# A change to a kernel

A Trainium2 kernel in Tile for eight cores. Each change is traced through the code before it is run; then its result is given, and at the end why.

## The inputs

From the reference program:

~~~python
kernel_name = 'mk_conv_attn_hybrid_d2_conv_nhwc256_5f5611'
~~~

The reference program's inputs, by name, type and shape, before any split over the cores:

~~~text
x: bfloat16 [8, 32, 32, 256]
L0_conv_Wq: bfloat16 [256, 256]
L0_conv_Wk: bfloat16 [256, 256]
L0_conv_Wv: bfloat16 [256, 256]
L0_conv_Wo: bfloat16 [256, 256]
L0_conv_ln_g: bfloat16 [32]
L0_conv_ln_b: bfloat16 [32]
L1_attn_Wk: bfloat16 [256, 256]
L1_attn_Wq: bfloat16 [256, 256]
L1_attn_Wv: bfloat16 [256, 256]
L1_ffn_Wr: bfloat16 [256, 8]
L1_ffn_br: bfloat16 [8]
L1_ffn_W1: bfloat16 [8, 256, 256]
L1_ffn_b1: bfloat16 [8, 256]
L1_ffn_g1: bfloat16 [8, 256]
L1_ffn_be1: bfloat16 [8, 256]
L1_ffn_m1: bfloat16 [8, 256]
L1_ffn_v1: bfloat16 [8, 256]
L1_ffn_W2: bfloat16 [8, 256, 256]
L1_ffn_b2: bfloat16 [8, 256]
L1_ffn_g2: bfloat16 [8, 256]
L1_ffn_be2: bfloat16 [8, 256]
L1_ffn_m2: bfloat16 [8, 256]
L1_ffn_v2: bfloat16 [8, 256]
L1_ffn_Wo: bfloat16 [8, 256, 256]
L1_ffn_bo: bfloat16 [8, 256]
~~~

## The kernel

This version passes the check below.

~~~python
import math
import numpy as np
import ml_dtypes
import concourse.bass as bass
from concourse import mybir
import concourse.libnrt as libnrt
BF = mybir.dt.bfloat16
F32 = mybir.dt.float32
U16 = mybir.dt.uint16
U32 = mybir.dt.uint32
ALU = mybir.AluOpType
ACT = mybir.ActivationFunctionType
AX = mybir.AxisListType
EN = mybir.EngineType
POOL = EN.Pool
GROUPS = [list(range(8))]
NH = 8
MW = 60 * 32
LAG = 6
ZW = 0
KINDS = "CBBCBACB"
LNEXP = "natural_log_exp_and_others"
def input_shard_spec():
    return {"x": (("core_a", "core_b", "hbm"), None, None, None)}
def _bf(a):
    return np.ascontiguousarray(a).astype(ml_dtypes.bfloat16)
def _tables():
    h = np.arange(NH, dtype=np.float64)
    gam = 1.0 - 2.0 ** (-2.0 - 5.0 * h / NH)
    jr = np.arange(4)[:, None, None, None]
    j2 = np.arange(32)[None, :, None, None]
    d1 = (np.arange(60) - 28)[None, None, :, None]
    i2 = np.arange(32)[None, None, None, :]
    dist = (np.abs(d1 - jr) + np.abs(i2 - j2)).reshape(128, MW)
    mask = gam[:, None, None] ** dist[None]
    half = 1.0 / 10000.0 ** np.linspace(0.0, 1.0, 16)
    ang = np.repeat(half, 2)
    i = np.arange(32)
    n = (i[:, None] + i[None, :]).reshape(1024)
    sin = np.sin(n[None, :] * ang[:, None])
    cos = np.cos(n[None, :] * ang[:, None])
    a1 = (gam[:, None, None] ** np.abs(i[:, None] - i[None, :])[None]).sum(-1)
    rs = (a1[:, :, None] * a1[:, None, :]).reshape(NH, 1024)
    qs = 32.0 ** -0.5 / np.sqrt(rs)
    qt = np.zeros((128, 2, 2, 1024))
    for hh in range(NH):
        p = slice(32 * (hh % 4), 32 * (hh % 4) + 32)
        qt[p, hh // 4, 0] = cos * qs[hh][None]
        qt[p, hh // 4, 1] = sin * qs[hh][None]
    kt = np.stack([np.tile(cos, (4, 1)), np.tile(sin, (4, 1))], 1)
    ident = np.eye(128)
    rot = np.zeros((128, 128))
    for m in range(64):
        rot[2 * m + 1, 2 * m] = -1.0
        rot[2 * m, 2 * m + 1] = 1.0
    blk = np.kron(np.eye(4), np.ones((32, 32)))
    cen = np.eye(128) - blk / 32.0
    caus = np.where(np.arange(128)[None, :] > np.arange(128)[:, None], -1.0e30, 0.0)
    cp = np.concatenate([ident, rot, cen, blk / 32.0, caus, np.ones((128, 128))], 1)
    g8 = np.kron(np.eye(16), np.ones((8, 8))) / 8.0
    return _bf(mask), _bf(qt), _bf(kt), _bf(cp), g8.astype(np.float32)
class _Engine:
    def __init__(self, plan, key, eng):
        self.plan, self.key, self.eng = plan, key, eng
    def __getattr__(self, name):
        fn = getattr(self.eng, name)
        if name in ("dma_start", "preload_act_table_set"):
            return fn
        def call(*a, **k):
            aps = [x for x in list(a[1:]) + [v for n, v in k.items() if n != "accum_out"] if hasattr(x, "tensor")]
            outs = [a[0]] + ([k["accum_out"]] if "accum_out" in k else [])
            self.plan.op(self.key, self.plan.cost(self.key, name, a, k, aps), outs, aps)
            return fn(*a, **k)
        return call
def _free(ap):
    n = 1
    for d in list(ap.shape)[1:]:
        n *= d
    return n
class _Plan:
    def __init__(self):
        self.clk = {e: 0.0 for e in "PADG"}
        self.wr, self.acc, self.rot = {}, {}, {}
        self.last = 0.0
    def cost(self, e, name, a, k, aps):
        n = max(_free(a[0]), max([_free(x) for x in aps if len(x.shape) > 1] + [0]) if e != "P" else 0)
        if e == "P":
            if name == "transpose":
                return 0.066
            n = _free(a[2])
            c = max(0.027, n / 1950.0)
            tp = k.get("tile_position")
            if tp is not None:
                par = 128.0 / max(a[1].shape[0] if a[1].shape[0] < 128 else a[1].shape[1], 32)
                c = c / par + 0.02
            return c
        psum = any("PSUM" in str(x.space) or "PS" == str(x.space)[-2:] for x in aps + [a[0]])
        if e == "A":
            c = 0.055 + n * 0.00083
            if any(n_ in k and hasattr(k[n_], "tensor") for n_ in ("bias", "scale")):
                c += 0.1
            return c
        if e == "G":
            return 0.04 + n * (0.002 if len(aps) > 1 else 0.001)
        two = a[0].dtype == BF or a[0].dtype == U16
        rate = 0.00104
        if two and not psum and name in ("tensor_tensor", "tensor_scalar", "tensor_copy") and all(x.dtype != F32 or _free(x) == 1 for x in aps):
            rate = 0.00052 if name == "tensor_tensor" else 0.00026
        return 0.068 + n * rate
    def op(self, e, c, outs, ins):
        t = self.clk[e]
        for x in list(outs) + list(ins):
            w = self.wr.get(x.tensor.name)
            if w is not None and x.tensor.name not in self.free:
                t = max(t, w[0] + (0.2 if w[1] != e else 0.0 if e == "P" else 0.06))
        f = t + c
        self.clk[e] = f
        for x in outs:
            self.wr[x.tensor.name] = (f, e)
        for x in list(outs) + list(ins):
            n = x.tensor.name
            self.acc[n] = max(self.acc.get(n, 0.0), f)
        self.last = max(self.last, f)
    free = ()
    def track(self, tag, bufs, tile):
        n = tile[:].tensor.name
        r = self.rot.setdefault(tag, [])
        if len(r) >= bufs:
            self.wr[n] = (self.acc.get(r[-bufs], 0.0), "X")
        r.append(n)
        return tile
    def slot(self, tag, bufs, k=0):
        r = self.rot.get(tag, [])
        return self.acc.get(r[-bufs + k], 0.0) + 0.2 if len(r) >= bufs - k and bufs > k else 0.0
    def at(self, tile):
        return self.wr.get(tile[:].tensor.name, (0.0, ""))[0] + 0.2
    def delay(self, tile, t):
        self.wr[tile[:].tensor.name] = (t, "X")
class _Stream:
    def __init__(self, gen, ok=None):
        self.gen, self.ok, self.ready, self.done = gen, ok, 0.0, False
def _run(pl, streams, until=None):
    for _ in range(5000):
        if until and until():
            return
        c = [s for s in streams if not s.done and (s.ok is None or s.ok())]
        if not c:
            return
        t = pl.clk["P"]
        s = next((s for s in c if s.ready <= t + 0.05), None) or min(c, key=lambda s: s.ready)
        pl.last = 0.0
        try:
            r = next(s.gen)
            if callable(r):
                s.ok, r = r, None
            s.ready = pl.last if r is None else r
        except StopIteration:
            s.done = True
    raise RuntimeError("no end")
def kernel(tc, ins, outs):
    nc = tc.nc
    pl = _Plan()
    te, se, ve, ge = (_Engine(pl, e, g) for e, g in zip("PADG", (nc.tensor, nc.scalar, nc.vector, nc.gpsimd)))
    out = outs[0].rearrange("b h w c -> b (h w) c")
    mask_d, qt_d, kt_d, cp_d, g8_d = _tables()
    mask_d = nc.inline_tensor(mask_d, name="c_mask")
    qt_d = nc.inline_tensor(qt_d, name="c_qt")
    kt_d = nc.inline_tensor(kt_d, name="c_kt")
    cp_d = nc.inline_tensor(cp_d, name="c_pack")
    g8_d = nc.inline_tensor(g8_d, name="c_g8")
    a2_dram = nc.dram_tensor("a2_scratch", (8, 256), BF)
    w_dram = [nc.dram_tensor("w_scratch%d" % i, (8, 512), BF) for i in range(2)]
    from contextlib import ExitStack
    with ExitStack() as st:
        cst = st.enter_context(tc.sbuf_pool(name="cst", bufs=1))
        wk = st.enter_context(tc.sbuf_pool(name="wk", bufs=2))
        sm = st.enter_context(tc.sbuf_pool(name="sm", bufs=2))
        msk_cm = ExitStack()
        msk = msk_cm.enter_context(tc.sbuf_pool(name="msk", bufs=1, side="right"))
        prb_cm = ExitStack()
        prb = prb_cm.enter_context(tc.sbuf_pool(name="prb", bufs=1, side="right"))
        pro_cm = ExitStack()
        pro = pro_cm.enter_context(tc.sbuf_pool(name="pro", bufs=1))
        sml = st.enter_context(tc.psum_pool(name="sml", bufs=2))
        ndp = st.enter_context(tc.psum_pool(name="ndp", bufs=2))
        big_cm = ExitStack()
        big = big_cm.enter_context(tc.psum_pool(name="big", bufs=2))
        st.enter_context(tc.manual_schedule(engines={EN.PE, EN.Activation, EN.DVE, EN.Pool}))
        def bigt(shape, dt=F32):
            return pl.track("big", 2, big.tile(shape, dt, name="bigt", tag="big"))
        def ndt(shape, dt=F32):
            return pl.track("ndt", 2, ndp.tile(shape, dt, name="ndt", tag="ndt"))
        def smlt(shape, dt=F32):
            return pl.track("sml", 2, sml.tile(shape, dt, name="smlt", tag="sml"))
        xd = ins["x"].rearrange("b h w c -> (b h w) c").rearrange("(t p) c -> p t c", p=128)
        x_sb = cst.tile([128, 8, 256], BF, name="x_sb")
        cp = cst.tile([128, 6, 128], BF, name="cp")
        cpd = cp_d[:].rearrange("p (a b) -> p a b", a=6)
        se.dma_start(out=cp[:, 0:2], in_=cpd[:, 0:2])
        for q in range(2):
            nc.sync.dma_start(out=x_sb[:, 4 * q:4 * q + 4], in_=xd[:, 4 * q:4 * q + 4])
        ident, rot, cen, blk, caus = (cp[:, i] for i in range(5))
        ones = cp[:, 5]
        def wload(name, eng):
            t = (cst if name == "L1_attn_Wv" else prb if name in ("L0_conv_Wo", "L1_attn_Wq", "L1_attn_Wk") else pro).tile([128, 2, 256], BF, name="ld_" + name)
            eng.dma_start(out=t[:], in_=ins[name].rearrange("(o p) i -> p o i", p=128))
            return t
        wk0 = wload("L0_conv_Wk", se)
        wq0 = wload("L0_conv_Wq", se)
        g8 = pro.tile([128, 128], F32, name="g8")
        ge.dma_start(out=g8[:], in_=g8_d[:])
        ktab = pro.tile([128, 2, 1024], BF, name="ktab")
        qtab = pro.tile([128, 2, 2, 1024], BF, name="qtab")
        mask = msk.tile([128, NH, MW], BF, name="mask")
        def tabs(t, d, c):
            nc.sync.dma_start(out=t[:, :, 512 * c:512 * c + 512], in_=d[:, :, 512 * c:512 * c + 512])
        def maskload(h):
            nc.sync.dma_start(out=mask[:, h:h + 2], in_=mask_d[h:h + 2].rearrange("h p c -> p h c"))
        tabs(ktab, kt_d, 0)
        tabs(qtab[:, 0], qt_d[:, 0], 0)
        wv0 = wload("L0_conv_Wv", se)
        se.dma_start(out=cp[:, 2:6], in_=cpd[:, 2:6])
        maskload(0)
        maskload(2)
        tabs(ktab, kt_d, 1)
        tabs(qtab[:, 1], qt_d[:, 1], 0)
        maskload(4)
        maskload(6)
        tabs(qtab[:, 0], qt_d[:, 0], 1)
        tabs(qtab[:, 1], qt_d[:, 1], 1)
        wo0 = wload("L0_conv_Wo", nc.sync)
        wq1 = wload("L1_attn_Wq", nc.sync)
        wk1 = wload("L1_attn_Wk", nc.sync)
        wv1 = wload("L1_attn_Wv", nc.sync)
        wr1 = cst.tile([128, 2, 8], BF, name="wr1")
        nc.sync.dma_start(out=wr1[:], in_=ins["L1_ffn_Wr"].rearrange("(o p) e -> p o e", p=128))
        lng = prb.tile([2, 32], BF, name="lng")
        ge.dma_start(out=lng[0:1], in_=ins["L0_conv_ln_g"].rearrange("(o p) -> o p", o=1))
        ge.dma_start(out=lng[1:2], in_=ins["L0_conv_ln_b"].rearrange("(o p) -> o p", o=1))
        br = prb.tile([128, 8], BF, name="br")
        ge.dma_start(out=br[:], in_=ins["L1_ffn_br"].rearrange("(o e) -> o e", o=1).broadcast_to([128, 8]))
        names = ["b1", "g1", "be1", "m1", "v1", "b2", "g2", "be2", "m2", "v2"]
        vec = prb.tile([16, 10, 128], BF, name="vec")
        for i, n in enumerate(names):
            ge.dma_start(out=vec[:, i], in_=ins["L1_ffn_" + n].rearrange("e (k h) -> (e k) h", k=2))
        bo = prb.tile([8, 256], BF, name="bo")
        ge.dma_start(out=bo[:], in_=ins["L1_ffn_bo"][:, :])
        W1 = cst.tile([128, 8, 2, 256], BF, name="W1")
        W2 = cst.tile([128, 8, 2, 256], BF, name="W2")
        W3 = cst.tile([128, 8, 2, 256], BF, name="W3")
        for t, n in ((W2, "W2"), (W3, "Wo"), (W1, "W1")):
            for q in range(2):
                nc.sync.dma_start(out=t[:, 4 * q:4 * q + 4], in_=ins["L1_ffn_" + n][4 * q:4 * q + 4].rearrange("e (o p) h -> p e o h", p=128))
        eps = cst.tile([128, 2], F32, name="eps")
        ve.memset(eps[:, 0:1], 1e-5)
        ve.memset(eps[:, 1:2], 1e-3)
        se.preload_act_table_set(LNEXP)
        def rsqrt(o, i, e, s=1.0):
            p = o.shape[0]
            t = sm.tile([p] + list(o.shape[1:]), F32, name="rs_t")
            se.activation(t[:], i, ACT.Ln, bias=eps[:p, e:e + 1], scale=s)
            se.activation(o, t[:], ACT.Exp, scale=-0.5)
        zer = cst.tile([128, 128], BF, name="zer")
        ve.memset(zer[:].bitcast(U32), 0)
        xT = []
        bst = sm.tile([128, 2, 2, 6], F32, name="bst")
        mv = sm.tile([128, 2, 2], F32, name="mv")
        for q in range(2):
            xt = ndt([128, 2, 512], BF)
            xT.append(xt)
            for kt in range(2):
                for t in range(4):
                    te.transpose(xt[:, kt, 128 * t:128 * t + 128], x_sb[:, 4 * q + t, 128 * kt:128 * kt + 128], ident)
            for kt in range(2):
                ve.bn_stats(bst[:, kt, q], xt[:, kt])
        wq_sb = pro.tile([128, 2, 2, 2, 128], BF, name="wq_sb")
        wk_sb = pro.tile([128, 2, 2, 2, 128], BF, name="wk_sb")
        IR = cp[:, 0:2].rearrange("p a b -> p (a b)")
        for src, dst in ((wk0, wk_sb), (wq0, wq_sb)):
            ps = bigt([128, 2, 2, 256])
            for kt in range(2):
                for o in range(2):
                    te.matmul(ps[:, kt, o], src[:, o, 128 * kt:128 * kt + 128], IR, start=True, stop=True)
            se.copy(dst[:].rearrange("p a b c d -> p (a b c d)"), ps[:].rearrange("p a b c -> p (a b c)"))
        wps = smlt([128, 512])
        def warm(n):
            for _ in range(n):
                te.matmul(wps[:], zer[:], x_sb[:, 0:2].rearrange("p a b -> p (a b)"), start=True, stop=True)
        for kt in range(2):
            ve.bn_aggr(mv[:, kt], bst[:, kt])
            ve.scalar_tensor_tensor(mv[:, kt, 1:2], mv[:, kt, 0:1], mv[:, kt, 0:1], mv[:, kt, 1:2], ALU.mult, ALU.add)
        warm(4)
        gps = smlt([128, 2, 2])
        te.matmul(gps[:].rearrange("p a b -> p (a b)"), g8[:], mv[:].rearrange("p a b -> p (a b)"), start=True, stop=True)
        warm(4)
        gv = sm.tile([128, 2], F32, name="gv")
        gst = sm.tile([128, 2, 2], F32, name="gst")
        ve.tensor_copy(gst[:], gps[:])
        for kt in range(2):
            ve.scalar_tensor_tensor(gv[:, kt:kt + 1], gst[:, kt, 0:1], gst[:, kt, 0:1], gst[:, kt, 1:2], ALU.mult, ALU.subtract)
        gr = sm.tile([128, 2], F32, name="gr")
        rsqrt(gr[:], gv[:], 0, -1.0)
        gnm = sm.tile([128, 2], F32, name="gnm")
        ve.scalar_tensor_tensor(gnm[:], gst[:, :, 0], -1.0, gr[:], ALU.mult, ALU.mult)
        xn = [[pro.tile([128, 512], BF, name="xn%d%d" % (kt, c)) for c in range(2)] for kt in range(2)]
        for c in range(2):
            se.activation(xn[0][c][:], xT[c][:, 0], ACT.Identity, bias=gnm[:, 0:1], scale=gr[:, 0:1])
            ve.tensor_scalar(xn[1][c][:], xT[c][:, 1], gr[:, 1:2], gnm[:, 1:2], ALU.mult, ALU.add)
        qp = cst.tile([128, 2, 1024], BF, name="qp")
        kp = cst.tile([128, 2, 2, 1024], BF, name="kp")
        par = cst.tile([128, 2], F32, name="par")
        for q in range(4):
            ge.memset(par[32 * q:32 * q + 32, 0:1], 1.0 - q % 2)
            ge.memset(par[32 * q:32 * q + 32, 1:2], q % 2)
        def qk_proj(dst, w, tab, hg, c, fast=False):
            cs = slice(512 * c, 512 * c + 512)
            pb, pa = smlt([128, 512]), smlt([128, 512])
            for v, ps in ((1, pb), (0, pa)):
                for kt in range(2):
                    te.matmul(ps[:], w[:, kt, hg, v], xn[kt][c][:], start=kt == 0, stop=kt == 1)
            rb = pro.tile([128, 512], BF, name="rb", bufs=2)
            se.copy(rb[:], pb[:])
            ta = pro.tile([128, 512], BF, name="ta", bufs=2)
            ve.tensor_tensor(ta[:], pa[:], tab[:, 0, cs], ALU.mult)
            (ve if fast else ge).tensor_tensor(rb[:], rb[:], tab[:, 1, cs], ALU.mult)
            if not fast:
                yield
            if dst is qp:
                ve.tensor_tensor(qp[:, hg, cs], ta[:], rb[:], ALU.add)
            else:
                ve.tensor_tensor(ta[:], ta[:], rb[:], ALU.add)
                if fast:
                    ve.tensor_scalar(kp[:, 0, hg, cs], ta[:], par[:, 0:1], None, ALU.mult)
                else:
                    se.activation(kp[:, 0, hg, cs], ta[:], ACT.Copy, scale=par[:, 0:1])
                ve.tensor_scalar(kp[:, 1, hg, cs], ta[:], par[:, 1:2], None, ALU.mult)
        v_sb = cst.tile([128, 8, 256], BF, name="v_sb")
        def v_proj(j):
            ps = smlt([128, 2, 256])
            for u in range(2):
                for kt in range(2):
                    te.matmul(ps[:, u], xn[kt][j // 2][:, 128 * (2 * (j % 2) + u):128 * (2 * (j % 2) + u) + 128], wv_sb[:, kt], start=kt == 0, stop=kt == 1)
            se.copy(v_sb[:, 2 * j:2 * j + 2].rearrange("p a b -> p (a b)"), ps[:].rearrange("p a b -> p (a b)"))
        for _ in qk_proj(kp, wk_sb, ktab, 0, 0, True):
            pass
        for _ in qk_proj(qp, wq_sb, qtab[:, 0], 0, 0, True):
            pass
        wv_sb = pro.tile([128, 2, 256], BF, name="wv_sb")
        ps = smlt([128, 2, 2, 128])
        for kt in range(2):
            for o in range(2):
                te.matmul(ps[:, kt, o], wv0[:, o, 128 * kt:128 * kt + 128], cen, start=True, stop=True)
        se.copy(wv_sb[:].rearrange("p a b -> p (a b)"), ps[:].rearrange("p a b c -> p (a b c)"))
        for j in range(2):
            v_proj(j)
        have = {("k", 0, 0), ("q", 0, 0), ("v", 0), ("v", 1)}
        def proj():
            v_proj(2)
            have.add(("v", 2))
            for kind, hg, c in (("k", 0, 1), ("v", 3, 0), ("k", 1, 0), ("q", 1, 0), ("k", 1, 1), ("q", 0, 1), ("q", 1, 1)):
                if kind == "v":
                    v_proj(3)
                    have.add(("v", 3))
                    yield from prep_a()
                else:
                    yield from qk_proj(*((kp, wk_sb, ktab) if kind == "k" else (qp, wq_sb, qtab[:, hg])), hg, c)
                    have.add((kind, hg, c))
                yield
        lgb = cst.tile([128, 2], F32, name="lgb")
        woT = cst.tile([128, 2, 256], BF, name="woT")
        wqkT = prb.tile([128, 2, 2, 256], BF, name="wqkT")
        wqk = cst.tile([128, 2, 256], BF, name="wqk")
        brf = cst.tile([128, 8], F32, name="brf")
        a1 = cst.tile([128, 16], F32, name="a1")
        c1 = cst.tile([128, 16], F32, name="c1")
        nc2 = cst.tile([128, 16], F32, name="nc2")
        cw = cst.tile([8, 256], BF, name="cw")
        a2b = prb.tile([128, 8, 256], BF, name="a2b")
        aff = prb.tile([16, 4, 128], F32, name="aff")
        tv = prb.tile([16, 4, 128], F32, name="tv")
        idf = prb.tile([16, 16], F32, name="idf")
        a2bf = prb.tile([16, 128], BF, name="a2bf")
        prepped, basics = [], []
        def prep_a():
            V = {n: vec[:, i] for i, n in enumerate(names)}
            ge.tensor_copy(idf[:], cp[:16, 0, :16])
            for l in range(2):
                s = str(l + 1)
                rsqrt(tv[:, 2 * l], V["v" + s], 1)
                ge.tensor_tensor(tv[:, 2 * l + 1], V["b" + s], V["m" + s], ALU.subtract)
                yield
            for l in range(2):
                s = str(l + 1)
                ge.tensor_tensor(aff[:, 2 * l], tv[:, 2 * l], V["g" + s], ALU.mult)
                ge.tensor_tensor(tv[:, 2 * l + 1], tv[:, 2 * l + 1], aff[:, 2 * l], ALU.mult)
                ge.tensor_tensor(aff[:, 2 * l + 1], tv[:, 2 * l + 1], V["be" + s], ALU.add)
                yield
            ge.tensor_copy(a2bf[:], aff[:, 2])
            nc.sync.dma_start(out=a2_dram[:, :].rearrange("e (k h) -> (e k) h", k=2), in_=a2bf[:])
            nc.sync.dma_start(out=a2b[:].rearrange("p a b -> p (a b)"), in_=a2_dram[:, :].rearrange("e k -> (e k)").rearrange("(o n) -> o n", o=1).broadcast_to([128, 2048]))
            pl.delay(a2b, pl.last + 5.0)
            prepped.append(1)
        def prep():
            lrep = prb.tile([2, 4, 32], BF, name="lrep")
            ve.tensor_copy(lrep[:], lng[:].unsqueeze(1).broadcast_to([2, 4, 32]))
            ps = smlt([128, 2])
            te.matmul(ps[:], lrep[:].rearrange("p a b -> p (a b)"), cp[:2, 0, 0:2], start=True, stop=True)
            ve.tensor_copy(lgb[:], ps[:])
            ve.tensor_copy(brf[:], br[:])
            ps = smlt([128, 2, 2, 128])
            for o in range(2):
                for i in range(2):
                    te.matmul(ps[:, i, o], wo0[:, o, 128 * i:128 * i + 128], ident, start=True, stop=True)
            ve.tensor_copy(woT[:].rearrange("p a b -> p (a b)"), ps[:].rearrange("p a b c -> p (a b c)"))
            yield
            for n, src in enumerate((wq1, wk1)):
                ps = smlt([128, 2, 2, 128])
                for o in range(2):
                    for i in range(2):
                        te.matmul(ps[:, i, o], src[:, o, 128 * i:128 * i + 128], ident, start=True, stop=True)
                ve.tensor_copy(wqkT[:, n].rearrange("p a b -> p (a b)"), ps[:].rearrange("p a b c -> p (a b c)"))
                yield
            ps = smlt([128, 2, 256])
            for ct in range(2):
                for ht in range(2):
                    te.matmul(ps[:, ct], wqkT[:, 0, ht, 128 * ct:128 * ct + 128], wqkT[:, 1, ht], start=ht == 0, stop=ht == 1)
            ve.tensor_scalar(wqk[:].rearrange("p a b -> p (a b)"), ps[:].rearrange("p a b -> p (a b)"), 1.0 / 16.0, None, ALU.mult)
            yield
            basics.append(1)
            ps = smlt([128, 4, 16])
            for v in range(4):
                te.transpose(ps[:, v], aff[:, v], idf[:])
            ve.tensor_copy(a1[:], ps[:, 0])
            ve.tensor_copy(c1[:], ps[:, 1])
            ve.tensor_scalar(nc2[:], ps[:, 3], -1.0, None, ALU.mult)
            yield
            c2d = prb.tile([128, 8, 17], BF, name="c2d")
            ge.memset(c2d[:], 0.0)
            for k in range(2):
                ge.tensor_scalar(c2d[:, :, 8 * k], nc2[:].rearrange("p (e k) -> p e k", k=2)[:, :, k], -1.0, None, ALU.mult)
            ps = smlt([8, 256])
            cf = c2d[:].rearrange("p a b -> p (a b)")
            for e in range(8):
                for k in range(2):
                    te.matmul(ps[:], cf[:, 8 * (2 * e + k):8 * (2 * e + k) + 8], W3[:, e, k], start=(e == 0 and k == 0), stop=(e == 7 and k == 1))
                if e % 2:
                    yield
            ve.tensor_tensor(cw[:], ps[:], bo[:], ALU.add)
            yield
        GT = [None] * 4
        pl.free = {kp[:].tensor.name, qp[:].tensor.name, v_sb[:].tensor.name}
        units = [(iq, hg, jt) for iq in range(4) for hg in range(2) for jt in range(8)]
        nun = len(units)
        ret_at = [0]
        def ret_ok():
            if ret_at[0] >= nun:
                return True
            iq, hg, jt = units[ret_at[0]]
            return {("k", hg, jt // 4), ("q", hg, iq // 2), ("v", jt // 2)} <= have
        def retention():
            pas, nd, todo, mult, absq = {}, {}, [], [], []
            def tail(iq, hg):
                ndx = nd.pop((iq, hg))
                num, den = ndx[:, 0], ndx[:, 1]
                if hg == 0:
                    GT[iq] = wk.tile([128, 2, 256], BF, name="gt", bufs=3), []
                gt, ready = GT[iq]
                nb = gt[:, hg]
                se.copy(nb, num)
                dc = wk.tile([128, 256], BF, name="dc", bufs=1)
                ve.tensor_scalar(dc[:], den, 1.0, 50000.0, ALU.max, ALU.min)
                yield
                sq = wk.tile([128, 2, 256], BF, name="sq", bufs=1)
                ve.tensor_tensor(sq[:, 0], nb, nb, ALU.mult)
                ve.scalar_tensor_tensor(sq[:, 1], dc[:], 1.0e-5, dc[:], ALU.mult, ALU.mult)
                yield
                vps = smlt([128, 256])
                te.matmul(vps[:], blk, sq[:, 0], start=True, stop=False)
                te.matmul(vps[:], blk, sq[:, 1], start=False, stop=True)
                lt = wk.tile([128, 256], BF, name="lt", bufs=1)
                lf = wk.tile([128, 256], F32, name="lf", bufs=1)
                se.activation(lf[:], vps[:], ACT.Ln)
                se.activation(lt[:], lf[:], ACT.Exp, scale=-0.5)
                yield
                ve.tensor_tensor(nb, nb, lt[:], ALU.mult)
                yield
                if hg:
                    pl.clk["A"] += 2.6
                    se.activation(gt[:], gt[:], ACT.Gelu, bias=lgb[:, 1:2], scale=lgb[:, 0:1])
                    se.preload_act_table_set(LNEXP)
                    ready.append(1)
            def step_tail():
                while todo:
                    try:
                        next(todo[0])
                        return
                    except StopIteration:
                        todo.pop(0)
            for idx in range(nun + LAG):
                old = idx - LAG
                if idx < nun:
                    iq, hg, jt = units[idx]
                    S = bigt([128, 4, 256])
                    for h in (0, 2, 1, 3):
                        r = 64 * (h // 2)
                        te.matmul(S[:, h], kp[r:r + 64, h % 2, hg, 128 * jt:128 * jt + 128], qp[r:r + 64, hg, 256 * iq:256 * iq + 256], start=True, stop=True, tile_position=(r, 0))
                if old >= 0:
                    oiq, ohg, ojt = units[old]
                    if ojt == 0:
                        nd[oiq, ohg] = ndt([128, 2, 256])
                        te.matmul(nd[oiq, ohg][:].rearrange("p a b -> p (a b)"), zer[:], qp[:, 0, 0:512], start=True, stop=False)
                    ndx = nd[oiq, ohg]
                    P, A = pas.pop(old)
                    for h in range(4):
                        hh = 4 * ohg + h
                        te.matmul(ndx[32 * h:32 * h + 32, 0], v_sb[:, ojt, 32 * hh:32 * hh + 32], P[:, h], start=False, stop=False, tile_position=(0, 32 * h))
                    for h in range(4):
                        te.matmul(ndx[32 * h:32 * h + 32, 1], ones[:, 0:32], A[:, h], start=False, stop=ojt == 7, tile_position=(0, 32 * h))
                gate = 0.0
                new = []
                if idx < nun:
                    gate = pl.slot("big", 2)
                    o = (8 * iq - 4 * jt + 28) * 32
                    P = pl.track("P", LAG + 2, msk.tile([128, 4, 256], BF, name="P", bufs=LAG + 2))
                    M = mask[:, 4 * hg:4 * hg + 4, o:o + 256]
                    ca, cd, cg = (pl.clk[e] for e in "ADG")
                    if cg <= ca + 0.9:
                        kind = "C"
                    elif cd + 0.8 < ca:
                        kind = "A"
                    else:
                        kind = "B"
                    if kind == "A":
                        ve.tensor_tensor(P[:], S[:], M, ALU.mult)
                    else:
                        Sb = pl.track("Sb", 4, msk.tile([128, 4, 256], BF, name="Sb", bufs=4))
                        se.copy(Sb[:], S[:])
                        if kind == "C":
                            ge.tensor_tensor(P[:], Sb[:], M, ALU.mult)
                        else:
                            new.append((P, Sb, M))
                    pas[idx] = [P, None]
                    absq.append((idx, idx + (4 if kind == "C" else 3 if kind == "A" else 2)))
                for P, Sb, M in mult:
                    ve.tensor_tensor(P[:], Sb[:], M, ALU.mult)
                mult = new
                for ent in [e for e in absq if e[1] <= idx]:
                    absq.remove(ent)
                    A = pl.track("A", LAG, msk.tile([128, 4, 256], BF, name="A", bufs=LAG))
                    P = pas[ent[0]][0]
                    pas[ent[0]][1] = A
                    ve.tensor_scalar(A[:].rearrange("p a b -> p (a b)").bitcast(U16), P[:].rearrange("p a b -> p (a b)").bitcast(U16), 0x7FFF, None, ALU.bitwise_and)
                if old >= 0 and ojt == 7:
                    todo.append(tail(oiq, ohg))
                step_tail()
                nx = idx + 1 - LAG
                if 0 <= nx < nun:
                    gate = max(gate, pl.at(pas[nx][1]) - 0.3)
                ret_at[0] = idx + 1
                yield gate
            while todo:
                step_tail()
                yield
        yT = cst.tile([128, 2, 1024], BF, name="yT")
        v1 = cst.tile([128, 8, 256], BF, name="v1")
        def layernorm(src, yb, x):
            bs = sm.tile([128, 2, 6], F32, name="ln_bs" + x, bufs=1)
            m = sm.tile([128, 2, 2], F32, name="ln_mv" + x, bufs=1)
            for t in range(2):
                ve.bn_stats(bs[:, t], src[:, t])
            for t in range(2):
                ve.bn_aggr(m[:, t], bs[:, t])
            yield
            r = sm.tile([128, 2], F32, name="ln_r" + x, bufs=1)
            l = sm.tile([128, 2], F32, name="ln_l" + x, bufs=1)
            se.activation(l[:], m[:, :, 1], ACT.Ln, bias=eps[:, 0:1])
            se.activation(r[:], l[:], ACT.Exp, scale=-0.5)
            yield
            for t in range(2):
                ve.tensor_scalar(yb[:, t], src[:, t], m[:, t, 0:1], r[:, t:t + 1], ALU.subtract, ALU.mult)
        T2 = [None, None]
        Y2 = [None, None]
        WB = [None, None]
        WT = [None, None]
        def transposed(src, dst):
            ps = smlt([128, 2, 256], BF)
            for t in range(2):
                for k in range(2):
                    te.transpose(ps[:, k, 128 * t:128 * t + 128], src[:, t, 128 * k:128 * k + 128], ident)
            se.copy(dst, ps[:])
        yv = [0]
        chained = [0]
        def chain(iq):
            ih, x = iq // 2, str(iq % 2)
            q2 = slice(2 * (iq % 2), 2 * (iq % 2) + 2)
            gt = GT[iq][0]
            if iq % 2 == 0:
                T2[ih] = ch.tile([128, 4, 256], F32, name="t2", bufs=2)
                Y2[ih] = ch.tile([128, 2, 512], BF, name="y2T", bufs=2)
            t2, y2T = T2[ih][:, q2], Y2[ih]
            t1 = ch.tile([128, 2, 256], F32, name="t1" + x)
            ps = smlt([128, 2, 256])
            for t in range(2):
                for k in range(2):
                    te.matmul(ps[:, t], gt[:, k, 128 * t:128 * t + 128], woT[:, k], start=k == 0, stop=k == 1)
            ve.tensor_tensor(t1[:], ps[:], x_sb[:, 2 * iq:2 * iq + 2], ALU.add)
            yield
            y = ch.tile([128, 2, 256], BF, name="y" + x)
            yield from layernorm(t1, y, x)
            yield
            transposed(y, yT[:, :, 256 * iq:256 * iq + 256])
            yield
            G = ch.tile([128, 2, 256], BF, name="G" + x)
            ps = smlt([128, 2, 256])
            for m in range(2):
                for k in range(2):
                    te.matmul(ps[:, m], wqk[:, k, 128 * m:128 * m + 128], yT[:, k, 256 * iq:256 * iq + 256], start=k == 0, stop=k == 1)
            se.copy(G[:], ps[:])
            ps = smlt([128, 2, 256])
            for u in range(2):
                t = 2 * iq + u
                for k in range(2):
                    te.matmul(ps[:, u], yT[:, k, 128 * t:128 * t + 128], wv1[:, k], start=k == 0, stop=k == 1)
            se.copy(v1[:, 2 * iq:2 * iq + 2], ps[:])
            while yv[0] < iq:
                yield lambda: yv[0] >= iq
            yv[0] = iq + 1
            yield
            pes, pTs, ris = {}, {}, {}
            def scores(t):
                n = 128 * (2 * iq + t + 1)
                cs = [(c, min(512, n - c)) for c in range(0, n, 512)]
                pss = []
                mx = sm.tile([128, 2], F32, name="mx" + x)
                for ci, (c, w) in enumerate(cs):
                    ps = smlt([128, 512])
                    pss.append(ps)
                    last = c + w == n
                    for k in range(2):
                        te.matmul(ps[:, :w], G[:, k, 128 * t:128 * t + 128], yT[:, k, c:c + w], start=k == 0, stop=(k == 1 and not last))
                    if last:
                        te.matmul(ps[:, w - 128:w], ident, caus, start=False, stop=True)
                    ve.tensor_reduce(mx[:, ci:ci + 1], ps[:, :w], AX.X, ALU.max, negate=True)
                if len(cs) > 1:
                    ve.tensor_tensor(mx[:, 0:1], mx[:, 0:1], mx[:, 1:2], ALU.min)
                pe = ch.tile([128, 1024], BF, name="pe" + x)
                rsum = sm.tile([128, 2], F32, name="rsum" + x)
                for ci, (c, w) in enumerate(cs):
                    se.activation(pe[:, c:c + w], pss[ci][:, :w], ACT.Exp, bias=mx[:, 0:1], accum_out=rsum[:, ci:ci + 1])
                if len(cs) > 1:
                    ve.tensor_tensor(rsum[:, 0:1], rsum[:, 0:1], rsum[:, 1:2], ALU.add)
                ri = sm.tile([128, 1], F32, name="ri" + x)
                ve.reciprocal(ri[:], rsum[:, 0:1])
                pes[t], ris[t] = pe, ri
            def turn(t):
                n = 2 * iq + t + 1
                pt = smlt([128, 8, 128], BF)
                for s in range(n):
                    te.transpose(pt[:, s], pes[t][:, 128 * s:128 * s + 128], ident)
                pTs[t] = ch.tile([128, 8, 128], BF, name="pT" + x)
                (se.copy if ih else ve.tensor_copy)(pTs[t][:, :n], pt[:, :n])
            def weigh(t):
                n = 2 * iq + t + 1
                po = smlt([128, 256])
                for s in range(n):
                    te.matmul(po[:], pTs[t][:, s], v1[:, s], start=s == 0, stop=s == n - 1)
                ve.scalar_tensor_tensor(t2[:, t], po[:], ris[t][:], t1[:, t], ALU.mult, ALU.add)
            scores(0)
            yield
            turn(0)
            yield
            scores(1)
            weigh(0)
            yield
            turn(1)
            yield
            weigh(1)
            yield
            y2 = ch.tile([128, 2, 256], BF, name="y" + x)
            yield from layernorm(t2, y2, x)
            yield
            transposed(y2, y2T[:, :, 256 * (iq % 2):256 * (iq % 2) + 256])
            chained[0] = iq + 1
            yield
        def router(ih):
            ps = smlt([128, 4, 8])
            for t in range(4):
                for k in range(2):
                    te.matmul(ps[:, t], Y2[ih][:, k, 128 * t:128 * t + 128], wr1[:, k], start=k == 0, stop=k == 1)
            lg = sm.tile([128, 32], F32, name="lg")
            ve.tensor_scalar(lg[:], ps[:].rearrange("p a b -> p (a b)"), 0.125, None, ALU.mult)
            la = cst.tile([128, 8, 32], F32, name="la%d" % ih)
            with tc.collective(replica_groups=GROUPS, shared_outs=[la[:]], sems=1) as cc:
                inc = cc.remote_dma_broadcast_einops(la[:], lg[:], remote_sem=cc.sems[0], repeat="R p f -> S p R f")
                cc.wait_inc(cc.sems[0], inc, acquire=[la[:]])
            pl.delay(la, pl.last + 4.0)
            yield pl.last + 4.0
            ls = sm.tile([128, 4, 8], F32, name="ls")
            ve.tensor_reduce(ls[:].rearrange("p a b -> p (a b)"), la[:].rearrange("p r f -> p f r"), AX.X, ALU.add)
            ve.tensor_tensor(ls[:], ls[:], brf[:].unsqueeze(1).broadcast_to([128, 4, 8]), ALU.add)
            m4 = sm.tile([128, 4], F32, name="m4")
            ve.tensor_reduce(m4[:], ls[:], AX.X, ALU.max)
            ve.tensor_tensor(ls[:], ls[:], m4[:].unsqueeze(2).broadcast_to([128, 4, 8]), ALU.subtract)
            se.activation(ls[:], ls[:], ACT.Exp)
            yield
            ve.tensor_reduce(m4[:], ls[:], AX.X, ALU.add)
            ve.reciprocal(m4[:], m4[:])
            wb = sm.tile([128, 4, 8], BF, name="wb")
            ve.tensor_tensor(wb[:], ls[:], m4[:].unsqueeze(2).broadcast_to([128, 4, 8]), ALU.mult)
            yield
            ps = smlt([8, 512], BF)
            for t in range(4):
                te.transpose(ps[:, 128 * t:128 * t + 128], wb[:, t], ident)
            wT = sm.tile([8, 512], BF, name="wT")
            WT[ih] = wT
            ve.tensor_copy(wT[:], ps[:])
            nc.sync.dma_start(out=w_dram[ih][:, :], in_=wT[:])
            wbc = ch.tile([128, 8, 512], BF, name="wbc", bufs=1)
            WB[ih] = wbc
            pl.delay(wbc, pl.last + 5.5)
            nc.sync.dma_start(out=wbc[:].rearrange("p a b -> p (a b)"), in_=w_dram[ih][:, :].rearrange("e t -> (e t)").rearrange("(o n) -> o n", o=1).broadcast_to([128, 4096]))
            yield
        def send(ob, o0, nt):
            evp = ev[:, :, o0 % 4:o0 % 4 + nt]
            with tc.collective(replica_groups=GROUPS, shared_outs=[evp], sems=1, stream="gather", alternate_barrier_sems=True) as cc:
                total = 0
                for arm in tc.SwitchCoreId([POOL]):
                    r = arm.logical % 8
                    if r:
                        dst = libnrt.logical_to_physical_core_id(arm.logical - r, arm.node_id_4)
                        d = libnrt.PhysicalAddress.from_phys(dst)
                        m = libnrt.get_dma_mask_from_physical(arm.pa.phys, dst)
                        if arm < 8:
                            total += bin(m).count("1")
                        cc.remote_dma(evp[:, r], ob, remote_sem=cc.sems[0], pid=d.pnc, routing_id=d.rid, dma_engine_mask=m)
                    else:
                        cc.wait_entry_barrier(synchronizes=[evp])
                for arm in tc.SwitchCoreId([POOL]):
                    if arm.logical % 8 == 0:
                        cc.wait_inc(cc.sems[0], total, acquire=[evp])
            for r in range(8):
                (nc.sync if r % 2 else se).dma_start(out=out[r, 128 * o0:128 * (o0 + nt)].rearrange("(t p) c -> p t c", p=128), in_=evp[:, r] if r else ob)
        H1 = {}
        late = [None, None]
        folded = [0]
        fpool = [None]
        def fold():
            for e in range(8):
                for k in range(2):
                    ge.tensor_tensor(W2[:, e, k], W2[:, e, k], a2b[:, e], ALU.mult)
                    folded[0] += 1
                    yield pl.clk["P"] + 0.7
        def fpt(shape):
            if fpool[0] is None:
                return smlt(shape)
            return pl.track("fpt", 4, fpool[0].tile(shape, F32, name="fpt", tag="fpt"))
        def fgate(k=0):
            return pl.slot("sml", 2, k) if fpool[0] is None else pl.slot("fpt", 4, k)
        def ffn(ih, lead, nb):
            h2 = late[ih].tile([128, 8, 2, 512], BF, name="h2")
            for i in range(8 + lead):
                if i < 8:
                    e = i
                    H1[e] = pl.track("h1%d" % ih, nb, late[ih].tile([128, 2, 512], BF, name="h1", bufs=nb))
                    for m in range(2):
                        ps = fpt([128, 512])
                        for k in range(2):
                            te.matmul(ps[:], W1[:, e, k, 128 * m:128 * m + 128], Y2[ih][:, k], start=k == 0, stop=k == 1)
                        c = 2 * e + m
                        se.activation(H1[e][:, m], ps[:], ACT.Relu, bias=c1[:, c:c + 1], scale=a1[:, c:c + 1])
                        yield fgate()
                if i < lead:
                    continue
                e = i - lead
                yield lambda: WB[ih] is not None
                yield max(fgate(), pl.at(H1[e]), pl.at(WB[ih]) - 0.5)
                while folded[0] < 2 * e + 2:
                    next(folding.gen)
                for m in range(2):
                    ps = fpt([128, 512])
                    for k in range(2):
                        te.matmul(ps[:], W2[:, e, k, 128 * m:128 * m + 128], H1[e][:, k], start=k == 0, stop=k == 1)
                    c = 2 * e + m
                    ve.scalar_tensor_tensor(h2[:, e, m], ps[:], nc2[:, c:c + 1], WB[ih][:, e], ALU.max, ALU.mult)
                    yield fgate()
            yield lambda: len(late) == 3
            ob = late[2].tile([128, 4, 256], BF, name="ob", bufs=2)
            for t in range(4):
                ps = fpt([128, 256])
                for e in range(8):
                    for k in range(2):
                        te.matmul(ps[:], h2[:, e, k, 128 * t:128 * t + 128], W3[:, e, k], start=(e == 0 and k == 0), stop=False)
                    if e == 3:
                        yield pl.clk["P"]
                te.matmul(ps[:], WT[ih][:, 128 * t:128 * t + 128], cw[:], start=False, stop=True)
                ve.tensor_tensor(ob[:, t], ps[:], T2[ih][:, t], ALU.add)
                yield fgate()
                if ih and t % 2:
                    send(ob[:, t - 1:t + 1], 4 * ih + t - 1, 2)
            if not ih:
                send(ob[:], 0, 4)
        def seq(*fs):
            for f in fs:
                yield from f
        def lazy(f, i):
            yield from f(i)
        ret = _Stream(retention(), ret_ok)
        pro_s = _Stream(proj())
        prep_s = _Stream(prep())
        folding = _Stream(fold(), lambda: prep_s.done)
        _run(pl, [pro_s, ret], lambda: pro_s.done)
        pro_cm.close()
        ch = st.enter_context(tc.sbuf_pool(name="ch", bufs=1, reuse_waits="tile"))
        def chains(iq):
            yield lambda: basics and GT[iq] is not None and GT[iq][1] and chained[0] >= iq - 1
            yield pl.clk["A"]
            yield from chain(iq)
        cs = [_Stream(chains(iq)) for iq in range(4)]
        rs = [_Stream(router(ih), lambda ih=ih: chained[0] >= 2 * ih + 2) for ih in range(2)]
        f0 = _Stream(ffn(0, 3, 4), lambda: chained[0] >= 2)
        _run(pl, [prep_s, folding] + cs + [ret], lambda: prep_s.done and folding.done)
        prb_cm.close()
        late[0] = st.enter_context(tc.sbuf_pool(name="late0", bufs=1, reuse_waits="tile"))
        _run(pl, rs[:1] + cs + [ret, f0], lambda: ret.done)
        msk_cm.close()
        big_cm.close()
        lt_ = st.enter_context(tc.sbuf_pool(name="late1", bufs=1, side="right", reuse_waits="tile"))
        late[1] = lt_
        late.append(lt_)
        ev = lt_.tile([128, 8, 4, 256], BF, name="ev")
        fpool[0] = st.enter_context(tc.psum_pool(name="fp", bufs=4, reuse_waits="tile"))
        ge.memset(ev[:].rearrange("p a b c -> p (a b c)").bitcast(U32), 0)
        f1 = _Stream(ffn(1, 8, 8), lambda: chained[0] >= 4 and f0.done)
        _run(pl, rs + cs + [f0, f1])
~~~

## The check

Each version is built for the chip and then run in the instruction-level simulator with its race detector on. The run must end, and the outputs must be finite and agree with the reference within bounds. A version can fail by a data race, a semaphore race, a deadlock, NaN or inf, wrong values, a read of memory that it has not written, or a refusal by the build. The simulator fills memory that was never written with NaN and refuses most reads of bytes that still belong to an earlier tile. Tile gives a tile its slot at its first write; tiles of one tag take their slots in the order in which the code first writes them, while other ready work may be reordered; a deadlock over slots is found when the kernel is built.

## Change 1, to the kernel above

~~~diff
--- before.py
+++ after.py
@@ -224,6 +224,12 @@
         maskload(2)
         tabs(ktab, kt_d, 1)
         tabs(qtab[:, 1], qt_d[:, 1], 0)
+        names = ["b1", "g1", "be1", "m1", "v1", "b2", "g2", "be2", "m2", "v2"]
+        vec = prb.tile([16, 10, 128], BF, name="vec")
+        for i, n in enumerate(names):
+            nc.sync.dma_start(out=vec[:, i], in_=ins["L1_ffn_" + n].rearrange("e (k h) -> (e k) h", k=2))
+        bo = prb.tile([8, 256], BF, name="bo")
+        nc.sync.dma_start(out=bo[:], in_=ins["L1_ffn_bo"][:, :])
         maskload(4)
         maskload(6)
         tabs(qtab[:, 0], qt_d[:, 0], 1)
@@ -239,12 +245,6 @@
         ge.dma_start(out=lng[1:2], in_=ins["L0_conv_ln_b"].rearrange("(o p) -> o p", o=1))
         br = prb.tile([128, 8], BF, name="br")
         ge.dma_start(out=br[:], in_=ins["L1_ffn_br"].rearrange("(o e) -> o e", o=1).broadcast_to([128, 8]))
-        names = ["b1", "g1", "be1", "m1", "v1", "b2", "g2", "be2", "m2", "v2"]
-        vec = prb.tile([16, 10, 128], BF, name="vec")
-        for i, n in enumerate(names):
-            ge.dma_start(out=vec[:, i], in_=ins["L1_ffn_" + n].rearrange("e (k h) -> (e k) h", k=2))
-        bo = prb.tile([8, 256], BF, name="bo")
-        ge.dma_start(out=bo[:], in_=ins["L1_ffn_bo"][:, :])
         W1 = cst.tile([128, 8, 2, 256], BF, name="W1")
         W2 = cst.tile([128, 8, 2, 256], BF, name="W2")
         W3 = cst.tile([128, 8, 2, 256], BF, name="W3")
@@ -361,10 +361,11 @@
                 if kind == "v":
                     v_proj(3)
                     have.add(("v", 3))
-                    yield from prep_a()
                 else:
                     yield from qk_proj(*((kp, wk_sb, ktab) if kind == "k" else (qp, wq_sb, qtab[:, hg])), hg, c)
                     have.add((kind, hg, c))
+                    if (kind, hg, c) == ("k", 1, 1):
+                        yield from prep_a()
                 yield
         lgb = cst.tile([128, 2], F32, name="lgb")
         woT = cst.tile([128, 2, 256], BF, name="woT")
@@ -427,6 +428,7 @@
             ve.tensor_scalar(wqk[:].rearrange("p a b -> p (a b)"), ps[:].rearrange("p a b -> p (a b)"), 1.0 / 16.0, None, ALU.mult)
             yield
             basics.append(1)
+            yield lambda: prepped
             ps = smlt([128, 4, 16])
             for v in range(4):
                 te.transpose(ps[:, v], aff[:, v], idf[:])
@@ -435,9 +437,9 @@
             ve.tensor_scalar(nc2[:], ps[:, 3], -1.0, None, ALU.mult)
             yield
             c2d = prb.tile([128, 8, 17], BF, name="c2d")
-            ge.memset(c2d[:], 0.0)
+            ve.memset(c2d[:], 0.0)
             for k in range(2):
-                ge.tensor_scalar(c2d[:, :, 8 * k], nc2[:].rearrange("p (e k) -> p e k", k=2)[:, :, k], -1.0, None, ALU.mult)
+                ve.tensor_scalar(c2d[:, :, 8 * k], nc2[:].rearrange("p (e k) -> p e k", k=2)[:, :, k], -1.0, None, ALU.mult)
             ps = smlt([8, 256])
             cf = c2d[:].rearrange("p a b -> p (a b)")
             for e in range(8):
@@ -456,6 +458,8 @@
             if ret_at[0] >= nun:
                 return True
             iq, hg, jt = units[ret_at[0]]
+            if ret_at[0] >= 14 and not basics:
+                return False
             return {("k", hg, jt // 4), ("q", hg, iq // 2), ("v", jt // 2)} <= have
         def retention():
             pas, nd, todo, mult, absq = {}, {}, [], [], []
@@ -806,9 +810,9 @@
             yield from f(i)
         ret = _Stream(retention(), ret_ok)
         pro_s = _Stream(proj())
-        prep_s = _Stream(prep())
+        prep_s = _Stream(prep(), lambda: ("q", 1, 0) in have)
         folding = _Stream(fold(), lambda: prep_s.done)
-        _run(pl, [pro_s, ret], lambda: pro_s.done)
+        _run(pl, [pro_s, prep_s, ret], lambda: pro_s.done)
         pro_cm.close()
         ch = st.enter_context(tc.sbuf_pool(name="ch", bufs=1, reuse_waits="tile"))
         def chains(iq):
~~~

### Trace

1. The diff, hunk by hunk.
 - Hunks 1 and 2: the ten `vec` loads and the `bo` load move from `ge` to `nc.sync`, ahead of `maskload(4)`. The tiles `vec` [16,10,128] and `bo` [8,256] stay in `prb`.
 - Hunk 3: `prep_a()` moves from after `v_proj(3)` to after `("k",1,1)` is added to `have`.
 - Hunk 4: `yield lambda: prepped` comes before the `aff` transposes.
 - Hunk 5: the `c2d` memset and two multiplies go from Pool to VectorE.
 - Hunk 6: `ret_ok` returns False from unit 14 until `basics`.
 - Hunk 7: `prep_s` is gated on `("q",1,0) in have` and joins the first `_run`, beside `pro_s`. It shares PSUM tag `sml`, two slots.

2. Hunks 1 and 2. `vec[:, i]` is written in [16,128] pieces from a matching `(e k) h` view, with no cast needed since the input list gives these sources as bfloat16 and the tiles are BF. If the inputs were float32, an HWDGE queue could not cast; the Trainium skill gives casts to GpSimd only. Do the sync loads prove the dtype? `wload("L0_conv_Wo", nc.sync)`, `wr1` and the `W1`–`W3` loads already put `ins[...]` into BF tiles through sync, and `wk0` through `se`. Vectors such as `br` and `lng` remain on `ge`, so those loads do not show the vectors' dtype. The input list gives them as bfloat16.

3. Hunk 5. `c2d` is [128,8,17] BF. `ve.memset(c2d[:], 0.0)` and the strided `c2d[:, :, 8 * k]` write SBUF, and `nc2` is SBUF F32, written by VectorE just before. These operands are legal, and Tile tracks the dependency. This closes.

4. Hunk 4, first readers. `aff` and `idf` are written in `prep_a` by `ge`. The transposes are now traced only after `prepped.append(1)`, so the writes precede the reads in the trace. `a2b` is read only by `fold`, gated on `prep_s.done`. Nothing unwritten is read.

5. Can the generators stop each other? `ret_ok` blocks at unit 14 until `basics`. `prep` reaches `basics` after four steps with no need of `ret`, once `("q",1,0)` is present, and `pro_s` has no gate. `prepped` comes from `pro_s`, which always advances. Host-side stalling closes.

6. The `sml` slots when `prep` and `proj` interleave. Which tiles live across a yield? The `wo0`, `wq1`/`wk1`, `wqk` and `[128,4,16]` tiles are evacuated before their yields. One is not: `ps = smlt([8, 256])` is written over `e` 0 to 7 with `if e % 2: yield`, and read only by `ve.tensor_tensor(cw[:], ps[:], bo[:], ALU.add)` after the fourth yield. So one of two slots is held over four yields.

7. What does `proj` allocate? `qk_proj` has `pb, pa = smlt([128, 512]), smlt([128, 512])` and issues all eight... correction: four matmuls, two per tile, before its first yield. It takes two tiles of the tag: `pb` is still unread by VectorE or ScalarE order when `pa` is traced, and `pa` must have a slot of its own or wait for an older tile.

8. Suppose `qk_proj` is traced inside the four yields. PE order becomes: `cw` matmuls e=0,1; `pb`; `pa`; `cw` matmuls e=2..7. `ps` holds one slot and `pb` takes the other. `pa` could instead take `pb`'s slot once `se.copy(rb[:], pb[:])` has read it. Does that save it? A free-pool allocation gives `pa` the slot released by `pb`, whose only reader `se.copy` depends on nothing later. In trace order, however, that copy comes after the `pa` matmuls, yet on ScalarE, whose queue does not wait for PE's later work. So a free pool lets `pa` wait for `pb`'s copy and proceed. Strict rotation would give `pa` the slot of `ps`, which is released by an add that follows `pa` on PE and on VectorE: a cycle.

9. Which allocation rule holds? The tile scheduler is described as allocating "slots from free pool". The host model `track` uses `r[-bufs]`, a rotation, but that is a cost estimate. The reverse case is the parent kernel: in its second `_run`, `tail` takes one `vps` per group and `chain` takes several `smlt` in turn beside the same open `ps`. Under rotation a second such tile would wait on `ps`; under a free pool it reuses the other slot. The window of four yields could hold more than one such tile there, though `prep` ranks ahead of the others, so this evidence is weak.

10. Is the interleaving reached? After `prepped`, `prep_s.ready` is 0.0, since its step with `basics.append(1)` issued no op. `pro_s` still has `("q",0,1)` and `("q",1,1)`. One trip, P clock 0 at the start of q(0,1): four matmuls take 4 × 0.263 = 1.05; `se.copy` ends near 1.2; the Pool multiply ends near 2.5; the VectorE `ta` ends near 1.85. `prep` then runs the `c2d` ops to about 2.35, PE waits to 2.55, and e=0,1 end near 3.07. `pro_s` is first in the list and ready at 2.5: its add ends near 3.0, which is at most 3.07 + 0.05, so q(1,1) is traced at once, with `ps` open. If Pool runs ahead instead, q(0,1) itself falls in the window, which spans about 2 µs. The overlap is therefore very likely.

11. Does the order stay fixed? `tc.manual_schedule(engines={EN.PE, EN.Activation, EN.DVE, EN.Pool})` names PE and VectorE, so e=2..7 stay behind `pa`. The outcome turns on step 9. With rotation the build finds the cycle. With a free pool, `pa` waits for `pb`'s copy and all proceeds.

12. Accumulation bits. While it is open, `ps` sits in a separate bank from `pb` and `pa`, and PSUM tiles are padded to a bank. The Trainium skill says `first_mm` clears only the bank holding the output, so an interleaved group does not disturb `ps`.

13. Weighing. Data order, first writes and host gating close. The single exposed place is `ps = smlt([8, 256])` held open while `qk_proj` takes two tiles of the same two-slot tag; its likely failure is a slot cycle at build. The line that would close it is `se.copy(rb[:], pb[:])`, if `pb`'s slot may be reused while `ps` stays. The forecast leans to deadlock.

Verdict before the run: it deadlocks (chance of passing: 42 in 100).

### Result

The version passed the check.

## Why change 1 passed

A near version read memory that it had not written, or went out of bounds:

~~~text
concourse.bass_interp.WorkerFailure: Worker process crashed during simulation: 1 (exit code 1), 2 (exit code 1), 3 (exit code 1), 4 (exit code 1), 5 (exit code 1), 6 (exit code 1), 7 (exit code 1), 8 (exit code 1)
Worker 1 raised RuntimeError: Attempt to read data for sbuf tensor lgb_322 (id: 51) accessed memory that's uninitialized
(The other workers' errors are in this exception's `raised`, and on stderr.)
~~~

From that version to this one:

~~~diff
--- before.py
+++ after.py
@@ -429,4 +429,5 @@
             yield
             basics.append(1)
+            yield lambda: prepped
             ps = smlt([128, 4, 16])
             for v in range(4):
@@ -458,4 +459,6 @@
                 return True
             iq, hg, jt = units[ret_at[0]]
+            if ret_at[0] >= 14 and not basics:
+                return False
             return {("k", hg, jt // 4), ("q", hg, iq // 2), ("v", jt // 2)} <= have
         def retention():
@@ -808,7 +811,7 @@
         ret = _Stream(retention(), ret_ok)
         pro_s = _Stream(proj())
-        prep_s = _Stream(prep())
+        prep_s = _Stream(prep(), lambda: ("q", 1, 0) in have)
         folding = _Stream(fold(), lambda: prep_s.done)
-        _run(pl, [pro_s, ret], lambda: pro_s.done)
+        _run(pl, [pro_s, prep_s, ret], lambda: pro_s.done)
         pro_cm.close()
         ch = st.enter_context(tc.sbuf_pool(name="ch", bufs=1, reuse_waits="tile"))
~~~

The easiest place to break was `lgb`. Its only writer is `ve.tensor_copy(lgb[:], ps[:])` in `prep()`. Its reader is the Gelu in `tail`, `bias=lgb[:, 1:2], scale=lgb[:, 0:1]`. The deciding rule comes from the code and the message: Tile sees a dependency only on a write already traced.

Unit 15 closes group (0,1), so its tail starts at idx 21. Four yields precede the Gelu, which is therefore traced at idx 25. Units 14 to 31 need only projections in `have` once `("k",1,1)` is there.

In the near version the first `_run` held only `pro_s` and `ret`. `prep_a` now came after `("k",1,1)`, and `pro_s` likely waited on its steps. The second `_run` lists `prep_s` first with `ready` 0.0, so its first step there makes the `lgb` copy before any further trip of `ret`. The reported uninitialized read of `lgb_322` therefore means that `ret` had reached idx 25 in the first `_run`, before any `prep` step.

Here `if ret_at[0] >= 14 and not basics` stops `ret` before unit 14, and `basics.append(1)` stands after the `lgb` copy. Adding `prep_s` to the first `_run` lets `basics` fill there. In the starting kernel nothing gated this either; likely the short remainder of `proj` after `("k",1,1)`, with `prep_a` already done, kept `ret` short of idx 25.

On a chip. No chip run of this version is shown, and a pass in the simulator leaves that open.

The trace in hindsight. Step 5 quoted the new `ret_ok` gate but asked only whether it could stall the host. Step 4 ended "Nothing unwritten is read" after checking `aff`, `idf` and `a2b`; no step visited `lgb`, whose write and Gelu read sit in different generators. Following `basics` back to the `lgb` copy and counting `tail`'s yields to idx 25 would have shown what the gate is for.

Steps 8 and 11 left the outcome between a free pool and strict rotation of the two `sml` slots; step 13 and the verdict then leaned to rotation and so to deadlock. Step 9 had cited allocation from a free pool, under which `pa` takes the slot that `se.copy(rb[:], pb[:])` releases, and had itself called the cost model's `r[-bufs]` only an estimate, so nothing it cited supported that lean. The build met no cycle. Whether `qk_proj` really fell inside the open `ps` is not shown by the run, and step 10's "very likely" left out the `ret` trips that move the same clocks, and the `aff` transposes with their three VectorE evacuations that come before the `c2d` ops.

To carry over. When generators are traced in an order set by a cost model, check for each tile written in one and read in another that an explicit gate puts the write first. A slot order used only to estimate time is no evidence of how the tile framework allocates.
